# A change to a kernel

A Trainium2 kernel in raw Bass. Each change is traced through the code before it is run; then its result is given, and at the end why.

## The inputs

From the reference program:

~~~python
kernel_name = 'mk_adaln_d2_jaxref_r8_f4f94f'
~~~

The reference program's inputs, by name, type and shape:

~~~text
L0_attn_hidden_states: float32 [8, 512, 128]
L0_attn_Wq: float32 [128, 1024]
L0_attn_Wk: float32 [128, 256]
L0_attn_Wv: float32 [128, 256]
L0_attn_Wo: float32 [1024, 128]
L0_ffn_gate_w: float32 [8, 128]
L0_ffn_w1: float32 [8, 128, 512]
L0_ffn_w2: float32 [8, 512, 128]
L0_c: float32 [8, 128]
L0_wmod: float32 [128, 768]
L1_attn_w_q: float32 [128, 128]
L1_attn_w_k: float32 [128, 128]
L1_attn_w_v: float32 [128, 128]
L1_attn_w_o: float32 [128, 128]
L1_attn_rel_emb: float32 [65, 8]
L1_ffn_W1: float32 [8, 128, 512]
L1_ffn_b1: float32 [8, 512]
L1_ffn_W2: float32 [8, 512, 128]
L1_ffn_b2: float32 [8, 128]
L1_ffn_Wr: float32 [128, 8]
L1_ffn_br: float32 [8]
L1_c: float32 [8, 128]
L1_wmod: float32 [128, 768]
~~~

## The kernel

This version passes the check below. Parts that the changes do not touch are left out, as marked.

~~~python
from contextlib import ExitStack
import concourse.bass as bass
import numpy as np
# ... lines 4 to 9 stand in the diff
P = 128
B, S, D = 8, 512, 128
NT = S // P
# ... lines 13 to 19 left out
GRP = 4
E, F = 8, 512
FC = F // P
CAP = 2 * S // E
HALF = 4
# ... lines 25 to 28 left out
NU = H0 // GRP * NT
AUX, CTX = 6, 7
BACKS = 4
PARTS_K, PARTS_Q = (0, 0, 1, 1, 0, 2), (0, 1, 0, 1, 2, 0)
ROWS = HD1 * len(PARTS_K)
# ... lines 34 to 39 stand in the diff
        self.engine, self.seen = engine, {}
    def wait_ge(self, sem, value):
        if value > self.seen.get(sem.name, 0):
            self.engine.wait_ge(sem, value)
            self.seen[sem.name] = value
# ... lines 45 to 47 left out
    def mark(self, ins):
        self.n += 1
        ins.then_inc(self.sem, 1)
    def wait(self):
        self.waits.wait_ge(self.sem, self.n)
class Step:
    def __init__(self, kind, **of):
        self.kind = kind
        self.of = of
        self.aux = self.pool = self.n = None
# ... lines 58 to 60 left out
    def __init__(self, aux=0, pool=0):
        self.steps, self.aux, self.pool, self.count = [], aux, pool, {}
    def add(self, kind, aux=0, pool=0, **of):
        s = Step(kind, **of)
        s.aux, s.n = self.aux, self.count.get(kind, 0)
        self.aux += aux
        self.pool += pool
        s.pool = self.pool
        self.count[kind] = s.n + 1
        self.steps.append(s)
        return s
# ... lines 72 to 81 left out
def shape_constants():
# ... lines 83 to 85 left out
    out = {
# ... lines 87 to 90 left out
        "chunk_mask": (p[None, :] % CH == p[:, None] // HD1).astype(np.float32),
        "iota": np.tile(np.arange(P, dtype=np.float32), (P, 1)),
        "iota_col": p[:, None].astype(np.float32),
    }
# ... lines 95 to 100 stand in the diff
    return out
def band_index():
    i = np.arange(CH)[:, None]
    e = np.arange(BAND_W)[None, :] - BAND_E0
    return np.clip(e - i, -RMAX, 0) + RMAX
def build(nc, t, out):
    ctx = ExitStack()
    with ctx:
        def sb(name, shape, dt=F32):
            return ctx.enter_context(nc.sbuf_tensor(name, shape, dt))
        def semaphore(name):
            return ctx.enter_context(nc.semaphore(name))
        psum = ctx.enter_context(nc.psum_tensor("psum", [P, 8, BANK], F32))
        xT = sb("xT", [P, B * S])
        ffw = sb("ffw", [P, 2 * E * F])
        w1 = ffw[:, 0:E * F].rearrange("p (e f) -> p e f", e=E)
        w2 = ffw[:, E * F:2 * E * F].rearrange("p (e c d) -> p e c d", e=E, c=FC)
        arena = sb("arena", [P, ARENA])
        ident = sb("ident", [P, P])
        ident_bf = sb("ident_bf", [P, P], BF16)
        neg_ident = sb("neg_ident", [P, P], BF16)
        ones_bf = sb("ones_bf", [P, P], BF16)
# ... lines 123 to 125 left out
        mod = sb("mod", [P, 2, 6, B])
# ... lines 127 to 132 left out
        hT = sb("hT", [P, 2, S])
# ... lines 134 to 149 left out
        def carve(shape, restart=False):
            if restart:
                Arena.at = 0
            n = int(np.prod(shape))
            a = arena[:, Arena.at:Arena.at + n]
            Arena.at += n
            assert Arena.at <= ARENA, Arena.at
            names = "abcd"[:len(shape)]
            if len(shape) == 1:
                return a
            return a.rearrange(f"p ({' '.join(names)}) -> p {' '.join(names)}",
                               **{k: v for k, v in zip(names, shape)})
# ... lines 162 to 182 left out
        Arena.at = attention_at
# ... lines 184 to 196 left out
        Arena.at = tables_at
# ... lines 198 to 210 left out
        Arena.at = back_at
# ... lines 212 to 225 left out
        sc, gt, eq1, cum1, ex, rw0, rw1, top = (
            small[:, 2 * E + k * NT * E:2 * E + (k + 1) * NT * E].rearrange("p (n e) -> p n e", n=NT)
# ... lines 228 to 241 stand in the diff
            tok = xn1 if L else xn[:, b * NT:(b + 1) * NT, :]
            z = b % 2 if L else which == "f"
            return (tok, SC_A, SH_A, z) if which == "a" else (tok, SC_B, SH_B, z)
# ... lines 245 to 262 left out
        order = Order(pool=4)
        add = order.add
        st_of, centered, normed_h, tokened = {}, {}, {}, {}
        projected, rotated, value_of, out_of, routed, late_of = {}, {}, {}, {}, {}, {}
        cm_at, cm_counts = {}, {"v": 0, "a": 0}
# ... lines 268 to 274 stand in the diff
                L, what, b, i, z = (p[k] for k in ("L", "what", "b", "i", "z"))
# ... lines 276 to 297 left out
        def norm(L, which, b):
            normed_h[L, which, b] = add("norm", aux=1, L=L, which=which, b=b)
# ... lines 300 to 383 left out
        def spread_steps(side, steps, first, last):
            for k, f in enumerate(steps):
                side.setdefault(first + k * (last - first + 1) // len(steps), []).append(f)
# ... lines 387 to 393 left out
        side = {-1: first + [all_x, lambda: add("constant_parts", pool=3)]}
# ... lines 395 to 474 left out
        def qmask(a):
            qmask_of[a] = add("qmask", pool=GRP, a=a)
        def back1(b):
            back1_of[b] = add("back1", aux=1, b=b)
# ... lines 479 to 486 stand in the diff
                B * NU: [lambda: back1(B - 1), lambda: finish1(B - 1)]}
# ... lines 488 to 493 left out
        for a in range(2, B * NG):
            n = NT * (a - 2) + 2
            side.setdefault(n, []).append(lambda a=a: qmask(a))
# ... lines 497 to 532 stand in the diff
        v_constants = [s for s in order.steps if s.kind == "v_constants"][0]
# ... lines 534 to 547 stand in the diff
        aux_full, aux_drained, pool_done, dve_chain = (
            semaphore(n) for n in ("aux_full", "aux_drained", "pool_done", "dve_chain"))
        x_full, x_loaded, moments_ready, normed, rot_a, swapped, key_rest = (
            semaphore(n) for n in ("x_full", "x_loaded", "moments_ready", "normed", "rot_a", "swapped", "key_rest"))
        scored, colmax_dve, colmax_act, diag_ready, shifted, prob_ready, ctx_full, ctx_drained, recip, folded = (
            semaphore(n) for n in ("scored", "colmax_dve", "colmax_act", "diag_ready", "shifted", "prob_ready",
                                   "ctx_full", "ctx_drained", "recip", "folded"))
        colmax_ready = {"v": colmax_dve, "a": colmax_act}
        r_shift, r_exp, router_done, e_shift, e_exp, rw_ready = (
            semaphore(n) for n in ("r_shift", "r_exp", "router_done", "e_shift", "e_exp", "rw_ready"))
        split_cast, parts_cast, onehot_ready, gathered, xin_done, gate_full, gate_done = (
            semaphore(n) for n in ("split_cast", "parts_cast", "onehot_ready", "gathered", "xin_done", "gate_full",
                                   "gate_done"))
# ... lines 561 to 569 stand in the diff
            eng.wait_ge(meet, 5 * (s.n + 1))
        def stack_value(b):
            return 16 * 6 * (b // 2 + 1)
        def drained(s):
            return s.aux + 1
# ... lines 575 to 585 left out
        with nc.Block() as block:
            @block.sync
            def _(sp):
# ... lines 589 to 598 left out
                sp.dma_start(rope0, t["rope0"]).then_inc(d_w0, 16)
                sp.dma_start(wq, t["Wq"]).then_inc(d_w0, 16)
                sp.dma_start(wv, t["Wv"]).then_inc(d_w0, 16)
                sp.dma_start(causal_f, t["causal"]).then_inc(d_x, 16)
                sp.dma_start(xn[:, NT:B * NT, :], x_tok[:, NT:B * NT, :]).then_inc(d_x, 16)
                wo_src = t["Wo"].rearrange("(m half a c p) d -> m half p c a d", m=KV0 // 2, half=2, a=2, c=2)
                for m in range(KV0 // 2):
                    for half in range(2):
                        for c in range(2):
# ... lines 608 to 613 stand in the diff
                        if s.n == 0:
                            sp.dma_start(iota, t["iota"]).then_inc(d_iota, 16)
                            sp.dma_start(iota_col, t["iota_col"]).then_inc(d_iota, 16)
                            sp.dma_start(w1, t["L0_w1"].rearrange("e d f -> d e f")).then_inc(d_ff0, 16)
                            sp.dma_start(w2, t["L0_w2"].rearrange("e (c p) d -> p e c d", p=P)).then_inc(d_ff0, 16)
                            for dst, src in ((wq1, "w_qT"), (wk1, "w_kT"), (wv1, "w_vT"), (wo1, "w_oT"),
                                             (fold, "fold"), (rope1, "rope1"), (band, "band"),
                                             (chunk_mask, "chunk_mask")):
# ... lines 622 to 636 stand in the diff
                        w.wait_ge(pool_done, s.pool)
                        if what == "query":
                            sp.dma_start(q_dram[b], qf).then_inc(d_qf, 16)
                        sp.dma_start(parts_dram[b, which], part[:, which, :, :]).then_inc(d_parts[what], 16)
                        w.wait_ge(d_parts[what], 16 * (b + 1))
                        if b < 2:
                            w.wait_ge(y_done, 2 * E)
                        else:
                            w.wait_ge(scored, UNITS + (b - 1) * NU)
                        for r, pp in enumerate(parts_of):
                            row = 64 * (b % 2) + HD1 * r
                            sp.dma_start(stack[row:row + HD1, :, :],
                                         parts_dram[b, which, :, pp, :].rearrange("(h d) s -> d h s", h=H1)).then_inc(
                                             d_stack[b % 2][what], 16)
                    elif s.kind == "qload":
                        a = s["a"]
                        b, g = divmod(a, NG)
                        if a >= 2:
                            w.wait_ge(pool_done, qmask_of[a - 2].pool)
# ... lines 656 to 665 stand in the diff
            def _(pe):
                w = Waits(pe)
                def mm(o, lhsT, rhs, start, stop=True):
                    return pe.matmul(o, lhsT, rhs, start=start, stop=stop, skip_group_check=True)
                w.wait_ge(silu_ready, 1)
                w.wait_ge(d_const, CONST)
# ... lines 672 to 690 left out
                for s in order.steps:
# ... lines 692 to 948 left out
                    elif k == "finish1":
                        w.wait_ge(aux_drained, max(s.aux, drained(back1_of[s["b"]])))
                        mm(psum[:, AUX, :], wo1, ctx1T, True).then_inc(aux_full, 1)
                    elif k == "router1":
                        b = s["b"]
                        w.wait_ge(d_router, 48)
                        w.wait_ge(aux_drained, max(s.aux, drained(normed_h[1, "f", b])))
                        for n in range(NT):
# ... lines 957 to 1013 stand in the diff
                w.wait_ge(d_const, CONST)
                act.activation(mod_e[:, :, :], modc[:, :, :], ACT.Exp, scale=-1.0).then_inc(mod_exp, 1)
                for s in order.steps:
# ... lines 1017 to 1019 left out
                    elif k == "xload":
                        b = s["b"]
                        w.wait_ge(x_full, b + 1)
                        act.copy(xT[:, b * S:(b + 1) * S], psum[:, b % 4, :]).then_inc(x_loaded, 1)
# ... lines 1024 to 1029 stand in the diff
                        _, sc_row, sh_row, z = tokens_of(L, s["which"], b)
                        w.wait_ge(mod_ready, 1)
                        w.wait_ge(aux_full, s.aux + 1)
                        act.activation(hT[:, z, :], psum[:, AUX, :], ACT.Identity, scale=mod[:, L, sc_row, b:b + 1],
                                       bias=mod[:, L, sh_row, b:b + 1]).then_inc(aux_drained, 1)
# ... lines 1035 to 1107 left out
                    elif k == "gather":
                        b = s["b"]
                        for q in range(2):
                            w.wait_ge(gathered, 2 * b + q + 1)
                            act.activation(xin[:, 4 * q:4 * q + 4, b, :],
                                           psum[:, 2 * (b % 2) + q, :].rearrange("p (x c) -> p x c", x=4),
                                           ACT.Identity, scale=mod[:, 0, SC_B, b:b + 1],
                                           bias=mod[:, 0, SH_B, b:b + 1]).then_inc(xin_done, 1)
                    elif k == "up0":
                        r = s["r"]
# ... lines 1118 to 1144 stand in the diff
                chain = Chain(w, dve_chain)
                dve.memset(ones_bf[:, :], 1.0)
                w.wait_ge(d_const, CONST)
# ... lines 1148 to 1175 left out
                for s in order.steps:
# ... lines 1177 to 1352 left out
                    elif k == "slots":
                        r = s["r"]
                        w.wait_ge(d_iota, 32)
                        w.wait_ge(backed, r - 3)
                        w.wait_ge(slots_full, r + 1)
                        dve.tensor_scalar(back[:, r % BACKS, :], psum[:, r % 4, :], iota_col[:, 0:1], None,
                                          ALU.is_equal).then_inc(back_ready, 1)
                    elif k == "back" and s["x"] == E - 1:
                        b = s["b"]
                        cols = slice(b * S, (b + 1) * S)
# ... lines 1363 to 1368 stand in the diff
                        dve.tensor_tensor(v_head[:, s["b"] % 2, :, 0:HD1],
                                          psum[:, AUX, :].rearrange("p (a d) -> p a d", d=HD1),
                                          rel0_row.unsqueeze(1).to_broadcast([P, NT * H1, HD1]),
# ... lines 1372 to 1397 left out
                    elif k == "router1":
# ... lines 1399 to 1422 left out
                        dve.tensor_tensor(ex, sc, top[:, :, 0:1].to_broadcast([P, NT, E]), ALU.subtract).then_inc(
                            e_shift, 1)
                    elif k == "weights1":
# ... lines 1426 to 1428 left out
                        chain.mark(dve.tensor_tensor(ex, ex, gt, ALU.mult))
                        chain.wait()
# ... lines 1431 to 1461 stand in the diff
                chain = Chain(w, pool_done)
# ... lines 1463 to 1471 left out
                for s in order.steps:
# ... lines 1473 to 1566 left out
                    elif k == "before_gather":
# ... lines 1568 to 1575 left out
                        chain.mark(pool.tensor_tensor(parts[z][:, 2, :], tok, parts[z][:, 1, :], ALU.subtract))
# ... lines 1577 to 1583 stand in the diff
    a = {k: np.ascontiguousarray(v) for k, v in inputs.items()}
    arrays = {
        "x": a["L0_attn_hidden_states"], "Wq": a["L0_attn_Wq"], "Wk": a["L0_attn_Wk"], "Wv": a["L0_attn_Wv"],
        "Wo": a["L0_attn_Wo"], "gateT": a["L0_ffn_gate_w"].T, "L0_w1": a["L0_ffn_w1"], "L0_w2": a["L0_ffn_w2"],
        "L0_cT": a["L0_c"].T, "L0_wmod": a["L0_wmod"], "L1_cT": a["L1_c"].T, "L1_wmod": a["L1_wmod"],
# ... lines 1589 to 1596 stand in the diff
    nc = bacc.Bacc("TRN2", target_bir_lowering=False, num_devices=1)
# ... lines 1598 to 1606 left out
~~~

## The check

Each version is built for the chip and then run in the instruction-level simulator with its race detector on. The run must end, and the outputs must be finite and agree with the reference within bounds. A version can fail by a data race, a semaphore race, a deadlock, NaN or inf, wrong values, a read of memory that it has not written, or a refusal by the build. The simulator fills memory that was never written with NaN and refuses most reads of bytes that still belong to an earlier tile. The race detector takes semaphore waits and drains, with what follows from them, as order. Queue order serves between TensorE's matmuls and transposes, except in the row-tile case below; on another engine it does not order a compute instruction's write after an earlier compute instruction's read, whatever the distance. It also counts as data races, when nothing orders them, two engines on one PSUM bank and 32-partition quadrant, reads included; two matmuls from different row tiles of one tiling mode into one bank and quadrant; and two Pool instructions in which different Q7 cores both read or both write the same 16 partitions, the cores being counted from each operand's start partition. A wait on an engine's compute instruction covers its earlier compute instructions. Most reads of SBUF or PSUM bytes last written under another tensor's name are refused, padding included.

## Change 1, to the kernel above

~~~diff
--- before.py
+++ after.py
@@ -4,6 +4,7 @@
 from concourse import mybir
 F32 = mybir.dt.float32
 BF16 = mybir.dt.bfloat16
+U32 = mybir.dt.uint32
 ALU = mybir.AluOpType
 ACT = mybir.ActivationFunctionType
 AX = mybir.AxisListType
@@ -34,6 +35,13 @@
 SH_A, SC_A, GA_A, SH_B, SC_B, GA_B = range(6)
 QUAD = 32
 TABLES1 = QUAD + 2 * S + 4 * D + BAND_W + (NCH + 2) * P + P + 1 + HD1
+SLOTS = 256
+TILES = 2 * B * S // SLOTS + E - 1
+TILES_OF = B * S // SLOTS
+ROW = D + 4
+PACK = 2 * F + FC + D
+PACKS, SENT = 3, 4
+TABLE2 = NT * E + 2 * NT + TILES_OF + TILES
 ARENA = 27360
 class Waits:
     def __init__(self, engine):
@@ -95,6 +103,16 @@
     fold = np.zeros((P, QUAD), np.float32)
     fold[p, p % HD1] = 1.0
     out["fold"] = fold
+    out["before"] = (p[:, None] < p[None, :]).astype(np.float32)
+    n = np.arange(NT)
+    out["table2"] = np.concatenate([
+        np.tile(np.arange(E) * B * S + 1, (P, NT)),
+        (np.arange(2)[:, None] * B * S + n[None, :] * P).reshape(1, -1) + p[:, None],
+        np.tile(np.arange(TILES_OF) * SLOTS, (P, 1)),
+        np.tile(np.arange(TILES), (P, 1))], 1).astype(np.float32)
+    empty = np.zeros((SLOTS, ROW), np.uint32)
+    empty[:, D] = 2 * B * S + np.arange(SLOTS)
+    out["empty"] = empty.view(np.float32)
     keep = np.ones((P, NT * E), np.float32)
     keep[:, 0::E] = 0.0
     out["keep"] = keep
@@ -228,14 +246,50 @@
             for k in range(1, 9))
         rw = [rw0, rw1]
         ngt = small[:, 2 * E + 9 * NT * E:2 * E + 9 * NT * E + NT]
-        hid1 = carve([2, FC, S], restart=True)
-        acc = carve([2, NT, D])
-        b1 = carve([E, FC])
-        b2 = carve([D])
-        rwT = carve([2, S])
-        out_tok = carve([2, NT, D])
+        class Left:
+            at = 0
+        def leave(shape):
+            n = int(np.prod(shape))
+            a = ffw[:, Left.at:Left.at + n]
+            Left.at += n
+            assert Left.at <= 2 * E * F
+            names = "abcd"[:len(shape)]
+            if len(shape) == 1:
+                return a
+            return a.rearrange(f"p ({' '.join(names)}) -> p {' '.join(names)}",
+                               **{k: v for k, v in zip(names, shape)})
+        x_tokens = leave([B, NT, D])
+        gain = leave([B, D])
+        sent_row = leave([2, 2, NT, ROW])
+        table2 = leave([TABLE2])
+        first_row = table2[:, 0:NT * E].rearrange("p (n e) -> p n e", n=NT)
+        token_row = table2[:, NT * E:NT * E + 2 * NT].rearrange("p (k n) -> p k n", k=2)
+        full_tiles = table2[0:1, NT * E + 2 * NT:NT * E + 2 * NT + TILES_OF]
+        tile_no = table2[0:1, NT * E + 2 * NT + TILES_OF:]
+        earlier_f = leave([P])
+        earlier = leave([P // 2]).bitcast(BF16)
+        mask_bf = leave([NT * E // 2]).bitcast(BF16)
+        rank_base = leave([B + 1, E])
+        dest = leave([2, 2, NT]).bitcast(U32)
+        place, is_high, low_w = (leave([NT, E]) for _ in range(3))
+        high, low = leave([NT]), leave([NT])
+        pack = carve([PACKS, PACK], restart=True)
+        got = carve([SENT, SLOTS // P, ROW])
+        got_T = carve([2, SLOTS])
+        hid1 = carve([2, FC, SLOTS])
+        y_sum = carve([2, SLOTS // P, D])
+        y_out = carve([SENT, SLOTS // P, D])
+        both = carve([B, 2, NT, D])
+        more = carve([E, TILES_OF])[0:1]
+        tiles_of, tiles_to = carve([E])[0:1], carve([E])[0:1]
+        passed = carve([TILES, E])[0:1]
+        tile_expert, tile_first, tile_unit = (carve([TILES])[0:1] for _ in range(3))
+        expert_no, unit_no = carve([TILES]).bitcast(U32)[0:1], carve([TILES]).bitcast(U32)[0:1]
         parts_dram = nc.dram_tensor("qk_parts", (B, 2, P, 3, S), BF16, kind="Internal").ap()
         q_dram = nc.dram_tensor("q_rotated", (B, P, S), F32, kind="Internal").ap()
+        sent = nc.dram_tensor("sent", ((E + 1) * B * S, ROW), F32, kind="Internal").ap()
+        sent_tiles = sent.rearrange("(u r) c -> u r c", r=SLOTS)
+        y_dram = nc.dram_tensor("y_rows", (2 * B * S + SLOTS, D), F32, kind="Internal").ap()
         out_v = out.rearrange("b (n p) d -> p (b n) d", p=P)
         x_tok = t["x"].rearrange("b (n p) d -> p (b n) d", p=P)
         def tokens_of(L, which, b):
@@ -268,7 +322,7 @@
         units = []
         turned = {"n": 0, "pending": [], "last": [None, None]}
         sel_at, split_at, parts_at, h1_made, value1_of, expanded, finished = {}, {}, {}, {}, {}, {}, {}
-        gm_of, turn_of, back1_of, qmask_of = {}, {}, {}, {}
+        gm_of, turn_of, back1_of, qmask_of, hrow_of, rank_of, gains_of = {}, {}, {}, {}, {}, {}, {}
         def finish_rotations():
             while turned["pending"]:
                 p = turned["pending"].pop(0)
@@ -479,8 +533,15 @@
         def finish1(b):
             finished[b] = add("finish1", aux=1, b=b)
         def route2(b):
+            def hrow():
+                hrow_of[b] = add("hrow", aux=1, b=b)
+            def rank():
+                rank_of[b] = add("rank", aux=1, b=b)
             return [lambda: tokens(1, "f", b), lambda: stat(1, "f", b), lambda: center(1, "f", b),
-                    lambda: norm(1, "f", b), lambda: add("router1", aux=1, b=b), lambda: add("weights1", b=b)]
+                    lambda: norm(1, "f", b), lambda: add("router1", aux=1, b=b), lambda: add("weights1", b=b),
+                    hrow, rank, lambda: add("send", b=b)]
+        def gains(half):
+            gains_of[half] = add("gains", aux=1, half=half)
         NG = H1 // GRP
         side = {-1: [lambda: qload(0), lambda: qload(1), lambda: value1(0), lambda: qmask(0), lambda: qload(2),
                      lambda: qmask(1), lambda: qload(3)],
@@ -497,36 +558,15 @@
         for a in range(NG, B * NG):
             n = max(NT * (a - 4) + 2, (a // NG - 1) * NU + 8)
             side.setdefault(n, []).append(lambda a=a: qload(a))
-        spread_steps(side, route2(0), (B - 1) * NU + 4, (B - 1) * NU + 11)
+        for b in range(B - 1):
+            spread_steps(side, route2(b), (b + 1) * NU + 6, (b + 1) * NU + 14)
+        side.setdefault(9, []).append(lambda: gains(0))
+        side.setdefault(11, []).append(lambda: gains(1))
         order1 = [(g, i, k0) for g in range(H1 // GRP) for i, k0 in ((1, 4), (3, 0), (0, 4), (2, 0))]
         attention(1, order1, side, lambda: None)
         barrier()
-        def before2(b):
-            return route2(b) + [lambda: add("weightsT", aux=1, b=b), lambda: add("bias2", aux=1, b=b)]
-        def after2(b):
-            return [lambda: add("residual2", aux=1, b=b), lambda: add("store", b=b)]
-        side = {}
-        for b in range(B):
-            if b + 1 < B:
-                for k, f in enumerate(before2(b + 1)):
-                    side.setdefault(b * E + k, []).append(f)
-                for k, f in enumerate(after2(b)):
-                    side.setdefault((b + 1) * E + 1 + 2 * k, []).append(f)
-        for f in before2(0)[6:]:
+        for f in route2(B - 1):
             f()
-        add("up1", r=0)
-        for r in range(B * E):
-            if r + 1 < B * E:
-                add("up1", r=r + 1)
-            for f in side.get(r, []):
-                f()
-            add("down1", r=r)
-        for f in after2(B - 1):
-            f()
-        bias_of = {s["b"]: s for s in order.steps if s.kind == "bias2"}
-        weightsT_of = {s["b"]: s for s in order.steps if s.kind == "weightsT"}
-        residual_of = {s["b"]: s for s in order.steps if s.kind == "residual2"}
-        router1_of = {s["b"]: s for s in order.steps if s.kind == "router1"}
         by_n = {u["n"]: u for u in units}
         UNITS = B * NU
         constants_of = [s for s in order.steps if s.kind == "constant_parts"]
@@ -534,14 +574,23 @@
         late_n = {s["u"]["n"]: s.n for s in order.steps if s.kind == "late"}
         POOL_KINDS = ("constant_parts", "stat", "project", "rotated", "late", "split_prob", "before_gather",
                       "v_constants", "qmask")
-        d_const, d_x0, d_x, d_w0, d_wo, d_ff0, d_w1, d_ff1, d_iota, d_w2, d_router = (
-            semaphore(n) for n in ("d_const", "d_x0", "d_x", "d_w0", "d_wo", "d_ff0", "d_w1", "d_ff1", "d_iota",
-                                   "d_w2", "d_router"))
+        d_const, d_x0, d_x, d_w0, d_wo, d_ff0, d_w1, d_iota, d_router, d_fill, d_table2 = (
+            semaphore(n) for n in ("d_const", "d_x0", "d_x", "d_w0", "d_wo", "d_ff0", "d_w1", "d_iota",
+                                   "d_router", "d_fill", "d_table2"))
         d_parts = {w: semaphore(f"d_parts_{w}") for w in ("key", "query")}
         d_qf = semaphore("d_qf")
         d_qraw = [semaphore(f"d_qraw{z}") for z in range(2)]
         d_stack = [{w: semaphore(f"d_stack_{w}{z}") for w in ("key", "query")} for z in range(2)]
         d_out = [semaphore(f"d_out{b}") for b in range(B)]
+        d_sent = [semaphore(f"d_sent{z}") for z in range(2)]
+        d_pack = [semaphore(f"d_pack{z}") for z in range(PACKS)]
+        d_got = [semaphore(f"d_got{z}") for z in range(SENT)]
+        d_y = [semaphore(f"d_y{z}") for z in range(SENT)]
+        d_both = [semaphore(f"d_both{b}") for b in range(B)]
+        tables_ready, row_ready, tiles_ready = (semaphore(n) for n in ("tables_ready", "row_ready", "tiles_ready"))
+        turn2_full, got_ready, up2_full, hid2_done, down2_full, y2_drained, y2_ready, both_added, out_ready = (
+            semaphore(n) for n in ("turn2_full", "got_ready", "up2_full", "hid2_done", "down2_full", "y2_drained",
+                                   "y2_ready", "both_added", "out_ready"))
         meet = semaphore("meet")
         mod_exp, silu_ready, mod_full, mod_ready, consts_ready = (
             semaphore(n) for n in ("mod_exp", "silu_ready", "mod_full", "mod_ready", "consts_ready"))
@@ -561,9 +610,8 @@
         up_full, hid_done, down_full, y_done, slots_full, back_ready, backed, x1_ready = (
             semaphore(n) for n in ("up_full", "hid_done", "down_full", "y_done", "slots_full", "back_ready", "backed",
                                    "x1_ready"))
-        band_ready, band_full, band_done, out_full, out_copied, slots_chosen = (
-            semaphore(n) for n in ("band_ready", "band_full", "band_done", "out_full", "out_copied",
-                                   "slots_chosen"))
+        band_ready, band_full, band_done, slots_chosen = (
+            semaphore(n) for n in ("band_ready", "band_full", "band_done", "slots_chosen"))
         CONST, W0, XREST, WO, W1 = 16 * 5, 16 * 5, 16 * 2, 16 * 9, 16 * 9
         def meet_all(eng, s):
             eng.drain().then_inc(meet, 1)
@@ -608,6 +656,9 @@
                             sp.dma_start(wo[half * HD0:(half + 1) * HD0, 4 * m + 2 * c:4 * m + 2 * c + 2, :],
                                          wo_src[m, half, :, c]).then_inc(d_wo, 16)
                 sp.dma_start(gate, t["gateT"]).then_inc(d_wo, 16)
+                for e in range(E + 1):
+                    sp.dma_start(sent_tiles[e * TILES_OF:(e + 1) * TILES_OF],
+                                 t["empty"].unsqueeze(0).to_broadcast([TILES_OF, SLOTS, ROW])).then_inc(d_fill, 16)
                 for s in order.steps:
                     if s.kind == "barrier":
                         meet_all(sp, s)
@@ -622,15 +673,12 @@
                                 sp.dma_start(dst, t[src]).then_inc(d_w1, 16)
                             sp.dma_start(rel0_row, t["rel_emb"][0:1, :].partition_broadcast(P)).then_inc(d_w1, 16)
                         elif s.n == 1:
-                            sp.dma_start(w1, t["L1_W1"].rearrange("e d f -> d e f")).then_inc(d_ff1, 16)
-                            sp.dma_start(w2, t["L1_W2"].rearrange("e (c p) d -> p e c d", p=P)).then_inc(d_ff1, 16)
+                            sp.dma_start(table2, t["table2"]).then_inc(d_table2, 16)
+                            sp.dma_start(earlier_f, t["before"]).then_inc(d_table2, 16)
                             sp.dma_start(wr, t["Wr"]).then_inc(d_router, 16)
                             sp.dma_start(keep, t["keep"]).then_inc(d_router, 16)
                             sp.dma_start(br_row, t["br"].rearrange("(a e) -> a e", a=1).partition_broadcast(P)).then_inc(
                                 d_router, 16)
-                        else:
-                            sp.dma_start(b1, t["b1"]).then_inc(d_w2, 16)
-                            sp.dma_start(b2[0:E, :], t["b2"]).then_inc(d_w2, 16)
                     elif s.kind == "rotated" and s["L"]:
                         b, what = s["b"], s["what"]
                         which, parts_of, stack = ((0, PARTS_K, k_st) if what == "key" else (1, PARTS_Q, q_st))
@@ -656,10 +704,39 @@
                         w.wait_ge(d_qf, 16 * (b + 1))
                         for h in range(GRP):
                             sp.dma_start(qraw[:, a % 2, h, :], q_repeated(b, GRP * g + h)).then_inc(d_qraw[a % 2], 16)
-                    elif s.kind == "store":
-                        b = s["b"]
-                        w.wait_ge(out_copied, b + 1)
-                        sp.dma_start(out_v[:, b * NT:(b + 1) * NT, :], out_tok[:, b % 2, :, :]).then_inc(d_out[b], 16)
+                def load_pack(t2):
+                    e = sp.value_load(expert_no[:, t2:t2 + 1], min_val=0, max_val=E)
+                    w.wait_ge(y2_drained, t2 - PACKS + 1)
+                    sp.dma_start(pack[:, t2 % PACKS, :], t["pack"][bass.ds(e, 1), :, :].rearrange("a p c -> p (a c)")
+                                 ).then_inc(d_pack[t2 % PACKS], 16)
+                def load_rows(t2):
+                    u = sp.value_load(unit_no[:, t2:t2 + 1], min_val=0, max_val=(E + 1) * TILES_OF - 1)
+                    w.wait_ge(d_y[t2 % SENT], 16 * SLOTS // P * (t2 // SENT))
+                    sp.dma_start(got[:, t2 % SENT, :, :],
+                                 sent_tiles[bass.ds(u, 1), :, :].rearrange("a (s p) c -> p (a s) c", p=P)).then_inc(
+                                     d_got[t2 % SENT], 16)
+                w.wait_ge(tiles_ready, 1)
+                for t2 in range(PACKS):
+                    load_pack(t2)
+                for z in range(2):
+                    w.wait_ge(d_sent[z], 16 * 2 * NT * B // 2)
+                load_rows(0)
+                load_rows(1)
+                for t2 in range(TILES):
+                    if t2 + 2 < TILES:
+                        load_rows(t2 + 2)
+                    if t2 and t2 + PACKS - 1 < TILES:
+                        load_pack(t2 + PACKS - 1)
+                for z in range(SENT):
+                    w.wait_ge(d_y[z], 16 * SLOTS // P * len(range(z, TILES, SENT)))
+                for b in range(B):
+                    for k in range(2):
+                        rows = slice((k * B + b) * S, (k * B + b + 1) * S)
+                        sp.dma_start(both[:, b, k, :, :], y_dram[rows, :].rearrange("(n p) d -> p n d", p=P)).then_inc(
+                            d_both[b], 16)
+                for b in range(B):
+                    w.wait_ge(out_ready, b + 1)
+                    sp.dma_start(out_v[:, b * NT:(b + 1) * NT, :], both[:, b, 0, :, :]).then_inc(d_out[b], 16)
                 for b in range(B):
                     sp.wait_ge(d_out[b], 16)
             @block.tensor
@@ -957,57 +1034,62 @@
                             ins = mm(psum[:, AUX, n * E:(n + 1) * E], hT[:, b % 2, n * P:(n + 1) * P], wr,
                                      start=(n == 0))
                         ins.then_inc(aux_full, 1)
-                    elif k == "weightsT":
-                        b = s["b"]
-                        w.wait_ge(rw_ready, b + 1)
+                    elif k == "gains":
+                        w.wait_ge(mod_ready, 1)
                         w.wait_ge(aux_drained, s.aux)
+                        for q in range(4):
+                            b = 4 * s["half"] + q
+                            ins = mm(psum[:, AUX, q * P:(q + 1) * P],
+                                     mod[:, 1, GA_B, b:b + 1].to_broadcast([P, P]), ident[:, :], start=(q == 0))
+                        ins.then_inc(aux_full, 1)
+                    elif k == "hrow":
+                        b = s["b"]
+                        w.wait_ge(aux_drained, max(s.aux, drained(normed_h[1, "f", b])))
                         for n in range(NT):
-                            ins = pe.transpose(psum[0:E, AUX, n * P:(n + 1) * P], rw[b % 2][:, n, :], ident[:, :])
+                            ins = pe.transpose(psum[:, AUX, n * P:(n + 1) * P], hT[:, b % 2, n * P:(n + 1) * P],
+                                               ident[:, :])
                         ins.then_inc(aux_full, 1)
-                    elif k == "bias2":
-                        b = s["b"]
-                        w.wait_ge(d_w2, 32)
-                        w.wait_ge(aux_drained, max(s.aux, drained(weightsT_of[b])))
-                        for n in range(NT):
-                            ins = mm(psum[:, AUX, n * P:(n + 1) * P], rwT[0:E, b % 2, n * P:(n + 1) * P], b2[0:E, :],
-                                     start=(n == 0))
+                    elif k == "rank":
+                        w.wait_ge(tables_ready, 1)
+                        w.wait_ge(rw_ready, s["b"] + 1)
+                        w.wait_ge(aux_drained, s.aux)
+                        mm(psum[:, AUX, 0:NT * E], earlier, mask_bf, start=True)
+                        for n in range(1, NT + 1):
+                            ins = mm(psum[:, AUX, n * E:(NT + 1) * E], ones_bf[:, :], mask_bf[:, 0:(NT + 1 - n) * E],
+                                     False)
                         ins.then_inc(aux_full, 1)
-                    elif k == "up1":
-                        r = s["r"]
-                        b, x = divmod(r, E)
-                        w.wait_ge(d_ff1, 32)
-                        w.wait_ge(aux_drained, drained(normed_h[1, "f", b]))
-                        for c in range(FC):
-                            if r:
-                                w.wait_ge(hid_done, 2 * E * FC + FC * (r - 1) + c + 1)
-                            mm(psum[:, c, :], w1[:, x, c * P:(c + 1) * P], hT[:, b % 2, :], True).then_inc(up_full, 1)
-                    elif k == "down1":
-                        r = s["r"]
-                        b, x = divmod(r, E)
-                        z, ky = r % 2, 4 + r % 2
-                        if r >= 2:
-                            w.wait_ge(y_done, 2 * E + r - 1)
-                        for n in range(NT):
-                            for c in range(FC):
-                                w.wait_ge(hid_done, 2 * E * FC + FC * r + c + 1)
-                                ins = mm(psum[:, ky, n * P:(n + 1) * P], hid1[:, z, c, n * P:(n + 1) * P],
-                                         w2[:, x, c, :], start=(n == 0 and c == 0), stop=(c == FC - 1))
-                        ins.then_inc(down_full, 1)
-                    elif k == "residual2":
-                        b = s["b"]
-                        w.wait_ge(y_done, 2 * E + E * (b + 1))
-                        w.wait_ge(aux_drained, s.aux)
-                        for n in range(NT):
-                            ins = pe.transpose(psum[:, AUX, n * P:(n + 1) * P], acc[:, b % 2, n, :], ident[:, :])
-                        ins.then_inc(aux_full, 1)
-                    elif k == "store":
-                        b = s["b"]
-                        w.wait_ge(aux_drained, drained(residual_of[b]))
-                        w.wait_ge(out_copied, b)
-                        for n in range(NT):
-                            ins = pe.transpose(psum[:, 7, n * P:(n + 1) * P],
-                                               xT[:, b * S + n * P:b * S + (n + 1) * P], ident[:, :])
-                        ins.then_inc(out_full, 1)
+                def turn2(t2):
+                    w.wait_ge(d_got[t2 % SENT], 16 * (t2 // SENT + 1))
+                    w.wait_ge(got_ready, t2 - 1)
+                    for h in range(SLOTS // P):
+                        ins = pe.transpose(psum[:, 4 + t2 % 2, h * P:(h + 1) * P], got[:, t2 % SENT, h, 0:D],
+                                           ident[:, :])
+                    ins.then_inc(turn2_full, 1)
+                def up2(t2):
+                    w.wait_ge(d_pack[t2 % PACKS], 16 * (t2 // PACKS + 1))
+                    w.wait_ge(got_ready, t2 + 1)
+                    for c in range(FC):
+                        w.wait_ge(hid2_done, FC * (t2 - 2) + c + 1)
+                        mm(psum[:, 2 * (t2 % 2) + c // 2, c % 2 * SLOTS:(c % 2 + 1) * SLOTS],
+                           pack[:, t2 % PACKS, c * P:(c + 1) * P], got_T[:, t2 % 2, :], True).then_inc(up2_full, 1)
+                def down2(t2):
+                    w.wait_ge(y2_drained, t2 - 1)
+                    for c in range(FC):
+                        w.wait_ge(hid2_done, FC * t2 + c + 1)
+                        for h in range(SLOTS // P):
+                            ins = mm(psum[:, 6 + t2 % 2, h * P:(h + 1) * P], hid1[:, t2 % 2, c, h * P:(h + 1) * P],
+                                     pack[:, t2 % PACKS, F + c * D:F + (c + 1) * D], start=(c + h == 0),
+                                     stop=(c == FC - 1))
+                    ins.then_inc(down2_full, 1)
+                turn2(0)
+                turn2(1)
+                up2(0)
+                for t2 in range(TILES):
+                    if t2 + 2 < TILES:
+                        turn2(t2 + 2)
+                    if t2 + 1 < TILES:
+                        up2(t2 + 1)
+                    down2(t2)
             @block.scalar
             def _(act):
                 w = Waits(act)
@@ -1024,6 +1106,8 @@
                     elif k == "tokens":
                         tok, _, _, _ = tokens_of(s["L"], s["which"], s["b"])
                         w.wait_ge(aux_full, s.aux + 1)
+                        if s["L"] and s["which"] == "f":
+                            act.copy(x_tokens[:, s["b"], :, :], psum[:, AUX, :].rearrange("p (n d) -> p n d", n=NT))
                         act.copy(tok, psum[:, AUX, :].rearrange("p (n d) -> p n d", n=NT)).then_inc(aux_drained, 1)
                     elif k == "norm":
                         L, b = s["L"], s["b"]
@@ -1118,27 +1202,29 @@
                         for c in range(FC):
                             w.wait_ge(up_full, FC * r + c + 1)
                             act.activation(hid0[:, r % 2, c, :], psum[:, c, :], ACT.Gelu).then_inc(hid_done, 1)
-                    elif k == "up1":
-                        r = s["r"]
-                        w.wait_ge(d_w2, 32)
-                        for c in range(FC):
-                            w.wait_ge(up_full, 2 * E * FC + FC * r + c + 1)
-                            act.activation(hid1[:, r % 2, c, :], psum[:, c, :], ACT.Gelu_apprx_tanh,
-                                           bias=b1[:, r % E, c:c + 1]).then_inc(hid_done, 1)
                     elif k == "router1":
                         w.wait_ge(e_shift, s["b"] + 1)
                         act.activation(ex, ex, ACT.Exp).then_inc(e_exp, 1)
-                    elif k == "bias2":
+                    elif k == "gains":
                         w.wait_ge(aux_full, s.aux + 1)
-                        act.copy(acc[:, s["b"] % 2, :, :],
-                                 psum[:, AUX, :].rearrange("p (n d) -> p n d", n=NT)).then_inc(aux_drained, 1)
-                    elif k == "store":
-                        b = s["b"]
-                        if b >= 2:
-                            w.wait_ge(d_out[b - 2], 16)
-                        w.wait_ge(out_full, b + 1)
-                        act.copy(out_tok[:, b % 2, :, :],
-                                 psum[:, 7, :].rearrange("p (n d) -> p n d", n=NT)).then_inc(out_copied, 1)
+                        act.copy(gain[:, 4 * s["half"]:4 * s["half"] + 4, :],
+                                 psum[:, AUX, :].rearrange("p (b d) -> p b d", b=4)).then_inc(aux_drained, 1)
+                    elif k == "hrow":
+                        b = s["b"]
+                        w.wait_ge(d_sent[b % 2], 16 * 2 * NT * (b // 2))
+                        w.wait_ge(aux_full, s.aux + 1)
+                        for h in range(2):
+                            ins = act.copy(sent_row[:, b % 2, h, :, 0:D],
+                                           psum[:, AUX, :].rearrange("p (n d) -> p n d", n=NT))
+                        ins.then_inc(aux_drained, 1)
+                for t2 in range(TILES):
+                    w.wait_ge(down2_full, t2 - 1)
+                    for c in range(FC):
+                        w.wait_ge(up2_full, FC * t2 + c + 1)
+                        act.activation(hid1[:, t2 % 2, c, :],
+                                       psum[:, 2 * (t2 % 2) + c // 2, c % 2 * SLOTS:(c % 2 + 1) * SLOTS],
+                                       ACT.Gelu_apprx_tanh, bias=pack[:, t2 % PACKS, 2 * F + c:2 * F + c + 1]
+                                       ).then_inc(hid2_done, 1)
             @block.vector
             def _(dve):
                 w = Waits(dve)
@@ -1363,6 +1449,10 @@
                         w.wait_ge(backed, E * (b + 1))
                         dve.scalar_tensor_tensor(xT[:, cols], psum[:, 4 + b % 2, :], mod[:, 0, GA_B, b:b + 1], xT[:, cols],
                                                  ALU.mult, ALU.add).then_inc(x1_ready, 1)
+                    elif k == "v_constants":
+                        w.wait_ge(d_table2, 32)
+                        dve.tensor_copy(earlier, earlier_f)
+                        dve.memset(rank_base[:, 0, :], 0.0).then_inc(tables_ready, 1)
                     elif k == "value1":
                         w.wait_ge(pool_done, v_constants.pool)
                         w.wait_ge(aux_full, s.aux + 1)
@@ -1431,31 +1521,106 @@
                         chain.mark(dve.tensor_reduce(ngt, ex, AX.X, ALU.add))
                         chain.wait()
                         chain.mark(dve.reciprocal(ngt, ngt))
+                        if b:
+                            w.wait_ge(aux_full, rank_of[b - 1].aux + 1)
+                        dve.tensor_copy(mask_bf, gt.rearrange("p n e -> p (n e)"))
                         chain.wait()
                         dve.tensor_tensor(rw[b % 2], ex, ngt.unsqueeze(2).to_broadcast([P, NT, E]), ALU.mult).then_inc(
                             rw_ready, 1)
-                    elif k == "weightsT":
+                    elif k == "rank":
+                        b = s["b"]
+                        z = b % 2
+                        def over_e(a):
+                            return a.unsqueeze(2).to_broadcast([P, NT, E])
+                        w.wait_ge(d_sent[z], 16 * 2 * NT * (b // 2))
+                        w.wait_ge(tables_ready, 1)
+                        if b:
+                            w.wait_ge(aux_drained, drained(rank_of[b - 1]))
                         w.wait_ge(aux_full, s.aux + 1)
-                        dve.tensor_copy(rwT[0:E, s["b"] % 2, :], psum[0:E, AUX, :]).then_inc(aux_drained, 1)
-                    elif k == "down1":
-                        r = s["r"]
-                        b, x = divmod(r, E)
-                        if x == 0:
-                            w.wait_ge(aux_drained, drained(bias_of[b]))
-                        else:
-                            w.wait_ge(y_done, 2 * E + r)
-                        w.wait_ge(down_full, 2 * E + r + 1)
-                        for n in range(NT):
-                            ins = dve.scalar_tensor_tensor(acc[:, b % 2, n, :], psum[:, 4 + r % 2, n * P:(n + 1) * P],
-                                                           rw[b % 2][:, n, x:x + 1], acc[:, b % 2, n, :],
-                                                           ALU.mult, ALU.add)
-                        ins.then_inc(y_done, 1)
-                    elif k == "residual2":
-                        b = s["b"]
-                        cols = slice(b * S, (b + 1) * S)
-                        w.wait_ge(aux_full, s.aux + 1)
-                        dve.scalar_tensor_tensor(xT[:, cols], psum[:, AUX, :], mod[:, 1, GA_B, b:b + 1], xT[:, cols],
-                                                 ALU.mult, ALU.add).then_inc(aux_drained, 1)
+                        chain.wait()
+                        chain.mark(dve.tensor_tensor(place, psum[:, AUX, 0:NT * E].rearrange("p (n e) -> p n e", n=NT),
+                                                     rank_base[:, b, :].unsqueeze(1).to_broadcast([P, NT, E]), ALU.add))
+                        dve.tensor_tensor(rank_base[:, b + 1, :], psum[:, AUX, NT * E:(NT + 1) * E],
+                                          rank_base[:, b, :], ALU.add).then_inc(aux_drained, 1)
+                        chain.wait()
+                        chain.mark(dve.tensor_tensor(place, place, first_row, ALU.add))
+                        chain.wait()
+                        chain.mark(dve.tensor_tensor(place, place, gt, ALU.mult))
+                        chain.wait()
+                        chain.mark(dve.tensor_reduce(high, place, AX.X, ALU.max))
+                        chain.mark(dve.tensor_reduce(low, place, AX.X, ALU.add))
+                        chain.wait()
+                        chain.mark(dve.tensor_tensor(is_high, place, over_e(high), ALU.is_equal))
+                        chain.mark(dve.tensor_tensor(low, low, high, ALU.subtract))
+                        chain.wait()
+                        chain.mark(dve.tensor_tensor(is_high, is_high, rw[z], ALU.mult))
+                        chain.mark(dve.tensor_scalar(dest[:, z, 0, :], high, -1.0, None, ALU.add))
+                        chain.mark(dve.tensor_scalar(dest[:, z, 1, :], low, -1.0, None, ALU.add))
+                        chain.wait()
+                        chain.mark(dve.tensor_tensor(low_w, rw[z], is_high, ALU.subtract))
+                        chain.mark(dve.tensor_reduce(sent_row[:, z, 0, :, D + 1], is_high, AX.X, ALU.add))
+                        chain.wait()
+                        chain.mark(dve.tensor_reduce(sent_row[:, z, 1, :, D + 1], low_w, AX.X, ALU.add))
+                        dve.tensor_scalar(sent_row[:, z, :, :, :].bitcast(U32)[:, :, :, D], token_row, float(b * S), None,
+                                          ALU.add).then_inc(row_ready, 1)
+                        if b == B - 1:
+                            w.wait_ge(aux_drained, drained(s))
+                            chain.mark(dve.tensor_tensor(
+                                more, rank_base[0:1, B, :].unsqueeze(2).to_broadcast([1, E, TILES_OF]),
+                                full_tiles.unsqueeze(1).to_broadcast([1, E, TILES_OF]), ALU.is_gt))
+                            chain.wait()
+                            chain.mark(dve.tensor_reduce(tiles_of, more, AX.X, ALU.add))
+                            chain.mark(dve.memset(passed[:, 0, :], 1.0))
+                            chain.wait()
+                            chain.mark(dve.tensor_tensor_scan(tiles_to, passed[:, 0, :], tiles_of, 0.0, ALU.mult,
+                                                              ALU.add))
+                            chain.wait()
+                            chain.mark(dve.tensor_tensor(
+                                passed, tile_no.unsqueeze(2).to_broadcast([1, TILES, E]),
+                                tiles_to.unsqueeze(1).to_broadcast([1, TILES, E]), ALU.is_ge))
+                            chain.wait()
+                            chain.mark(dve.tensor_reduce(tile_expert, passed, AX.X, ALU.add))
+                            chain.wait()
+                            chain.mark(dve.tensor_tensor(passed, passed,
+                                                         tiles_of.unsqueeze(1).to_broadcast([1, TILES, E]), ALU.mult))
+                            chain.mark(dve.tensor_copy(expert_no, tile_expert))
+                            chain.wait()
+                            chain.mark(dve.tensor_reduce(tile_first, passed, AX.X, ALU.add))
+                            chain.wait()
+                            chain.mark(dve.scalar_tensor_tensor(tile_unit, tile_expert, float(TILES_OF), tile_no,
+                                                                ALU.mult, ALU.add))
+                            chain.wait()
+                            dve.tensor_tensor(unit_no, tile_unit, tile_first, ALU.subtract).then_inc(tiles_ready, 1)
+                def rows_T(t2):
+                    w.wait_ge(turn2_full, t2 + 1)
+                    w.wait_ge(up2_full, FC * (t2 - 1))
+                    dve.tensor_copy(got_T[:, t2 % 2, :], psum[:, 4 + t2 % 2, 0:SLOTS]).then_inc(got_ready, 1)
+                rows_T(0)
+                rows_T(1)
+                for t2 in range(TILES):
+                    z = t2 % SENT
+                    if t2 + 2 < TILES:
+                        rows_T(t2 + 2)
+                    w.wait_ge(down2_full, t2 + 1)
+                    w.wait_ge(y2_ready, t2 - 1)
+                    dve.tensor_tensor(y_sum[:, t2 % 2, :, :],
+                                      psum[:, 6 + t2 % 2, 0:SLOTS].rearrange("p (s d) -> p s d", d=D),
+                                      pack[:, t2 % PACKS, 2 * F + FC:PACK].unsqueeze(1).to_broadcast(
+                                          [P, SLOTS // P, D]), ALU.add).then_inc(y2_drained, 1)
+                    w.wait_ge(y2_drained, t2 + 1)
+                    w.wait_ge(d_y[z], 16 * SLOTS // P * (t2 // SENT))
+                    for h in range(SLOTS // P):
+                        ins = dve.tensor_scalar(y_out[:, z, h, :], y_sum[:, t2 % 2, h, :], got[:, z, h, D + 1:D + 2],
+                                                None, ALU.mult)
+                    ins.then_inc(y2_ready, 1)
+                for b in range(B):
+                    w.wait_ge(aux_drained, drained(gains_of[b // 4]))
+                    w.wait_ge(both_added, b + 1)
+                    chain.mark(dve.tensor_tensor(both[:, b, 0, :, :], both[:, b, 0, :, :],
+                                                 gain[:, b, :].unsqueeze(1).to_broadcast([P, NT, D]), ALU.mult))
+                    chain.wait()
+                    dve.tensor_tensor(both[:, b, 0, :, :], both[:, b, 0, :, :], x_tokens[:, b, :, :],
+                                      ALU.add).then_inc(out_ready, 1)
             @block.gpsimd
             def _(pool):
                 w = Waits(pool)
@@ -1577,7 +1742,28 @@
                     elif k == "v_constants":
                         chain.wait()
                         chain.mark(pool.memset(v_head[:, :, :, :].rearrange("p a b c -> p (a b c)"), 1.0))
+                    elif k == "send":
+                        b = s["b"]
+                        w.wait_ge(d_fill, 16 * (E + 1))
+                        w.wait_ge(aux_drained, drained(hrow_of[b]))
+                        w.wait_ge(row_ready, b + 1)
+                        for h in range(2):
+                            for n in range(NT):
+                                pool.indirect_dma_start(
+                                    sent, bass.IndirectOffsetOnAxis(ap=dest[:, b % 2, h, n:n + 1], axis=0),
+                                    sent_row[:, b % 2, h, n, :], None).then_inc(d_sent[b % 2], 16)
                     assert chain.n == s.pool or k not in POOL_KINDS, (k, chain.n, s.pool)
+                for t2 in range(TILES):
+                    z = t2 % SENT
+                    w.wait_ge(y2_ready, t2 + 1)
+                    for h in range(SLOTS // P):
+                        pool.indirect_dma_start(
+                            y_dram, bass.IndirectOffsetOnAxis(ap=got[:, z, h, D:D + 1].bitcast(U32), axis=0),
+                            y_out[:, z, h, :], None).then_inc(d_y[z], 16)
+                for b in range(B):
+                    w.wait_ge(d_both[b], 32)
+                    pool.tensor_tensor(both[:, b, 0, :, :], both[:, b, 0, :, :], both[:, b, 1, :, :],
+                                       ALU.add).then_inc(both_added, 1)
 def kernel(**inputs):
     import concourse.bacc as bacc
     from concourse.bass_utils import run_bass_kernel_spmd
@@ -1589,8 +1775,10 @@
         "w_qT": a["L1_attn_w_q"].T, "w_kT": a["L1_attn_w_k"].T, "w_vT": a["L1_attn_w_v"].T,
         "w_oT": a["L1_attn_w_o"].T, "rel_emb": a["L1_attn_rel_emb"],
         "band": a["L1_attn_rel_emb"][band_index()].transpose(0, 2, 1).reshape(P, BAND_W),
-        "L1_W1": a["L1_ffn_W1"], "b1": a["L1_ffn_b1"].reshape(E, FC, P).transpose(2, 0, 1),
-        "L1_W2": a["L1_ffn_W2"], "b2": a["L1_ffn_b2"],
+        "pack": np.concatenate([
+            a["L1_ffn_W1"], a["L1_ffn_W2"].reshape(E, FC, P, D).transpose(0, 2, 1, 3).reshape(E, P, F),
+            a["L1_ffn_b1"].reshape(E, FC, P).transpose(0, 2, 1),
+            np.broadcast_to(a["L1_ffn_b2"][:, None, :], (E, P, D))], 2)[[*range(E), E - 1]],
         "Wr": a["L1_ffn_Wr"], "br": a["L1_ffn_br"],
     }
     arrays.update(shape_constants())
~~~

### Trace

1. The hunks, in order.
- `U32`; constants SLOTS=256, TILES=39, TILES_OF=16, ROW=132, PACK=1156, PACKS=3, SENT=4, TABLE2=95.
- Host tables `before`, `table2`, `empty`.
- New views in `ffw` (`leave`) and in `arena` (`pack` to `unit_no`); DRAM `sent`, `y_dram`.
- Step order: `route2` gains hrow, rank, send; routes 0 to 6 now stand in layer-1 attention, route 7 behind the last barrier.
- New semaphores; `d_ff1`, `d_w2`, `out_full`, `out_copied` go.
- SP: fill of `sent`, table loads, register-indexed `load_pack` and `load_rows`, gather of `both`, store.
- PE: gains, hrow, rank on bank 6; `turn2` banks 4-5, `up2` banks 0-3, `down2` banks 6-7.
- ACT: `x_tokens`, `gain`, `sent_row` copies, Gelu loop.
- DVE: tables, mask, rank arithmetic, tile tables, expert epilogue.
- Pool: indirect scatters, add of both halves.
- Host `pack` with nine entries.

2. Space. No new `sb` tensor. `leave` in floats: 4096+1024+2112+95+128+64+16+72+16+96+8 = 7727 of 8192. Arena: 3468+1056+512+2048+512+1024+4096 = 12716, plus 128+16+312+117+78 = 13367 of 27360. Semaphores grow by about 30 against the 256 on the core, of which some are reserved. `earlier` starts at float 7455, 4-byte aligned, which serves bf16. All fit.

3. Reuse of `ffw` and `arena`. `table2` and `earlier_f` load under `s.n == 1`, behind `meet_all`, where the L1 weights loaded before, so layer-0 reads of `w1`, `w2` are drained. The views keep the name `ffw`. Arena views are first written after the last barrier: `more` onward under `b == B - 1`, `pack` and `got` after `tiles_ready`.

4. `up2` and its banks. For t2=0: c=0 goes to bank 0 columns 0:256, c=1 to bank 0 columns 256:512, c=2 and c=3 to bank 1 likewise. Odd t2 uses banks 2 and 3. The removed `up1` gave each c its own bank, `psum[:, c, :]`. The second `start=True` clears bits, not data, and nothing accumulates here, so values survive.

5. Does ACT read a bank while PE writes it? PE, t2=0, c=0: `w.wait_ge(hid2_done, FC * (t2 - 2) + c + 1)` is −7, no wait; the matmul raises `up2_full` to 1. For c=1 the value is −6, again no wait, and the matmul writes bank 0 columns 256:512. ACT, t2=0, c=0: `down2_full >= -1` is dropped, `w.wait_ge(up2_full, FC * t2 + c + 1)` asks for 1, then it reads `psum[:, 0, 0:256]` on all 128 partitions. That wait covers matmul c=0 and earlier ones, not c=1. PE's c=1 matmul waits for nothing from ACT's c=0 read either: the first positive `hid2_done` wait on PE is in `down2(0)`, after `up2(1)`. The Trainium skill, "PSUM — Partial Sum Buffer", states that two engines on one bank and quadrant collide even at disjoint columns, and the check counts that pair as a data race. The ACT read of c=0 and the PE write of c=1 are unordered in bank 0.

6. The same pair on later trips. For c=2, ACT waits for 3 and reads bank 1 while c=3 writes it. At t2=2, c=0 PE waits `hid2_done >= 1` only and writes bank 0, where ACT's read of tile 0, c=1 (value 2) stands; `down2(0)` came earlier on PE and waited up to 4, which closes that one. At t2=20, ACT c=0 waits for 81, PE's c=1 waits `hid2_done >= 74`, tile 18's work; still unordered. At t2=38 it is 153 against 146. Every tile carries the conflict.

7. Could something fail before tile 0? Bank 6 in attention: gains, hrow and rank each wait `aux_drained >= s.aux`, and each drain increments once (ACT for gains and hrow, DVE for rank). In DVE rank, `place` reads the bank before the instruction carrying `aux_drained`, and a wait on an engine's instruction covers earlier ones. The `x_tokens` copy precedes the incrementing copy in the same way.

8. Bank 6 at `down2(0)`. Its own wait is `y2_drained >= -1`, none. PE has waited `d_pack[0]`, issued after `tiles_ready`, which DVE raises after waiting `drained(s)` of rank 7; ACT's hrow 7 drain is covered by PE's rank wait on `s.aux`. Ordered through that chain.

9. `mask_bf`, `gt`, `rank_base`. The copy into `mask_bf` waits for rank b−1's `aux_full`; PE reads after `rw_ready >= b+1`, raised by a later DVE instruction. Rank at b reads `rank_base[:, b]` after `drained(rank_of[b - 1])`, or `tables_ready` at b=0. The writes of `gt` lie in lines left out.

10. Rank matmul. `earlier` × `mask_bf` fills columns 0:32 with start; n=1 writes 8:40 from mask 0:32, n=4 writes 32:40 from mask 0:8. Column block j gains mask block j−n; block 4 has its bits clear, so n=1 overwrites and the rest add to the total. Widths 32, 24, 16, 8 agree on both sides.

11. `sent_row` and `dest` reuse. `d_sent[z]` gains 8×16 = 128 per batch; ACT and DVE wait `128 * (b // 2)`: b=2 waits 128, b=7 waits 384. Send b is issued only after `row_ready >= b+1`, so 128 cannot be met by its increments. SP's final wait 16·2·4·8//2 = 512 equals four batches. `row_ready` rides on the last DVE instruction, covering the weight columns. Whether the detector treats unordered indirect scatters into `sent` as overlapping is not settled by the printed lines; their rows are distinct, e·4096 + rank.

12. Tile loop counts. `load_rows(4)` waits `d_y[0] >= 32`, tile 0's two scatters; `load_pack(3)` waits `y2_drained >= 1`, which follows `down2(0)` and so ACT's bias reads of slot 0. On SP `load_rows(4)` comes at t2=2, after `load_pack(3)` at t2=1; tile 0 needs only rows 0 to 2 and packs 0 and 1, tile 1 rows 3 and pack 2, so no cycle forms. Final waits: slots 0-2 hold 10 tiles (320), slot 3 holds 9 (288). `turn2(2)` waits `got_ready >= 1` before rewriting bank 4; `rows_T(2)` waits `up2_full >= 4` before rewriting `got_T[:, 0]`.

13. Padding rows. Empty slots carry index 8192+slot, unique within one DMA and below 8448 rows; different tiles write the same dump rows without order, a possible later race. Spare tiles take expert 8, `pack` entry 8, unit 128 + t − first ≤ 128+7, inside 144. These come after tile 0's activation.

14. Legality. The uint32 outputs of DVE arithmetic, the stride-0 `lhsT` in gains and `sp.value_load` rest on the builder; the Trainium skill does not say. PSUM writes are fp32, each DVE instruction has at most one PSUM input, Pool touches none, and indirect DMAs go from GpSimd.

15. Weighing. The pair of step 5 has no ordering wait on any schedule and is met at the first expert tile, ahead of the dump-row overlap of step 13. Steps 7 to 11 found no earlier fault in the printed lines, and step 14 shows no stated rule broken. The expected first failure is a PSUM bank conflict on bank 0 between ACT's Gelu read of chunk 0 and PE's matmul of chunk 1.

Verdict before the run: it fails with a data race (chance of passing: 4 in 100).

### Result

The version failed with a data race.

~~~text
PsumBankConflict: PSUM bank conflict (core 0): Activation READ(psum) and the earlier PE WRITE(psum) both use PSUM bank 0, partitions 0-31, and nothing orders them: the earlier instruction is PE instruction #10516 and engine Activation is only synchronized with PE instructions through #10515.
Prior Instruction I-14129 :  PE Matmult out=[dt.float32@psum_set+256:[[4096, 128], [1, 256]]] in=[dt.float32@arena_set+4524:[[27360, 128], [1, 256]], dt.float32@arena_set+128:[[27360, 128], [1, 128]]] start_tensor_calc=True stop_tensor_calc=True tile_size=(128, 128) tile_position=(0, 0)  update:S[up2_full]++1
Current Instruction I-16997 : ACT Activation wait:S[up2_full]>=1 out=[dt.float32@arena_set+5036:[[27360, 128], [1, 256]]] in=[dt.float32@psum_set:[[4096, 128], [1, 256]], dt.float32@arena_set+1024:[[27360, 128], [1, 1]], 1, 0] func=ActivationFunctionType.Gelu_apprx_tanh  update:S[hid2_done]++1
~~~

## Trying a fix

Step 5 found this fault. PE Matmult I-14129 writes `psum_set+256`, chunk 1; ACT I-16997 reads `psum_set`, chunk 0, after `S[up2_full]>=1`. #10515 is chunk 0, #10516 chunk 1. The Gelu must wait for both matmuls of its bank; `down2(t2 - 2)` already orders the reverse direction.

~~~diff
--- before.py
+++ after.py
@@ -1221,5 +1221,5 @@
                     w.wait_ge(down2_full, t2 - 1)
                     for c in range(FC):
-                        w.wait_ge(up2_full, FC * t2 + c + 1)
+                        w.wait_ge(up2_full, FC * t2 + c // 2 * 2 + 2)
                         act.activation(hid1[:, t2 % 2, c, :],
                                        psum[:, 2 * (t2 % 2) + c // 2, c % 2 * SLOTS:(c % 2 + 1) * SLOTS],
~~~

Chunks 0 and 1 now wait for 4·t2+2, chunks 2 and 3 for 4·t2+4, so no Gelu reads a bank with a matmul pending. PE reuses the banks only after `down2(t2 - 2)` has waited for all four Gelus. No cycle or space is added: `up2` waits only on older tiles. The remaining risk is what the first fault hid: unordered scatters to the same dump rows of `y_dram`, and values resting on left-out lines. Chance of passing: 62 in 100.

The patched version failed with a data race.

~~~text
RaceCondition: Single-core race (core 0)
WRITE(y_rows) without proper synchronization with prior op WRITE(y_rows) that updates d_y0 to 304, but this WRITE only waited on d_y0 >= 288. Both are SDMA packets (numbered per (queue, engine) ring, over the whole run, in the order their producers registered them): prior is packet #136 on SWDGE queue 0 (qPoolDynamic) engine 3; current is packet #138 on SWDGE queue 0 (qPoolDynamic) engine 3: same ring (engine 3), but no packet from #136 up to (not including) #138 carries DMB or WB, and a bit on the later packet itself orders nothing before it. Remedy: DMB or WB on the earlier packet (or one be [cut]
[cut]
~~~

### A second try, on top of the first

The bank conflict is gone; a fault it hid shows, the one step 13 suspected. Two packets write one `y_rows` row. `d_y0` reaches 288 after nine tiles (9 · 32), so 304 is tile 36, h=0. The likely count is one packet per DMA and ring: 64 sends, then 64 + 2·36 = 136, making #138 tile 37, h=0. Both likely hold empty slots; every empty slot carries index 8192+slot from `empty`, equal in all tiles. Tile 37 knows only `d_y0>=288`, through DVE's wait for tile 33 and older work. The ring does not order the writes. Each scatter has to follow the previous tile's completion. A Pool wait supplies that without larger tables; the two DMAs within a tile name distinct rows. The message's remedy is cut.

~~~diff
--- before.py
+++ after.py
@@ -1757,4 +1757,5 @@
                     z = t2 % SENT
                     w.wait_ge(y2_ready, t2 + 1)
+                    w.wait_ge(d_y[(t2 - 1) % SENT], 16 * SLOTS // P * ((t2 - 1) // SENT + 1))
                     for h in range(SLOTS // P):
                         pool.indirect_dma_start(
~~~

Tile 37 now waits `d_y[0]` >= 320, both scatters of tile 36, and the chain orders all older tiles. Tile 0 asks for 0, which `Waits` drops. Later increments of the same semaphore come from tile t2+3, after this wait. The awaited scatters are already issued and depend on nothing newer, so no cycle forms. The remaining risk is the final gather and add, or wrong values from left-out lines. Chance of passing: 80 in 100.

The patched version passed the check.

The passed run confirms both waits together, for the checker; it was not run on a chip. The patch cures both faults and gives up overlap between tiles' scatters. "Each scatter has to follow the previous tile's completion" is too strict: only scatters that can name the same row need the order. The wait stands on every tile because which tiles hold empty slots is settled only at run time; distinct dump rows per tile in `empty`, with a larger `y_dram`, would be another place. Two corrections: `up2` also waits for its own tile, `w.wait_ge(got_ready, t2 + 1)`; and `d_y0>=288` stems from DVE's tile 36 wait for tile 32, not "tile 33".

## Why change 1 failed

The first rule comes from the check and from the Trainium skill, "PSUM — Partial Sum Buffer": two engines must not use one bank and quadrant unordered, even at disjoint columns. The removed `up1` was protected by giving each chunk its own bank, `psum[:, c, :]`.

The second rule comes from the race detector and from the Trainium skill, "DMA: Bandwidth & Descriptors": a later write is not ordered after an earlier write, even within one ring of one queue and engine; a wait for the full completion count orders them. The removed layer-1 code had no scatters.

A chip could be harmed by the first fault: by the PSUM page, where the two accesses overlap in time, the overlap raises `PSUM_COLLISION` and the reader mostly gets wrong data (not run on a chip). The second touches rows from 8192 up, which the gather into `both` never reads. By the printed lines, no output depends on the order that the last wait adds; it is the check that needs it.

The trace in hindsight. Step 5 decided the first run, and step 13 foresaw the second race, between tiles' writes of the same dump rows. Step 2 has false arena sums: "+4096 = 12716" and "13367 of 27360". `both` is 8·2·4·128 = 8192 floats, so the sums are 16812 and 17463, which still fit. Steps 3 and 9 rested partly on left-out lines. The build accepted the operands doubted in step 14, and the runs passed the scatters into `sent` of step 11 without a report; the latter holds for the checker only. The patched version passed with the dump rows still shared but their writes ordered.

To carry over. When a change narrows matmul outputs so that two chunks share one PSUM bank, check that each read by another engine is ordered against every matmul into the same bank and quadrant: either the reader's wait covers the matmul, or the matmul waits for the read. A wait for the chunk being read does not by itself order a later chunk's matmul. Check likewise that scatters which may name the same row, dump rows included, are ordered by a completion wait.
